# A change to a kernel

A Trainium2 kernel in raw Bass. Each change is traced through the code before it is run; then its result is given, and at the end why.

## The inputs

From the reference program:

~~~python
kernel_name = 'mk_adaln_ffn_d1_seqx_r4_5651e8'
_drawn_inputs = setup_inputs
def setup_inputs(seed: int=0):
    np.random.seed(seed)
    _w = jnp.asarray
    def _rec_inputs():
        import jax
        import jax.numpy as jnp
        _rk = jax.random.key(seed)
        x = 7.22e-05 + 1 * jax.random.normal(jax.random.fold_in(_rk, 1), (8, 512, 256), jnp.float32)
        _lenS = 512 - jax.random.randint(jax.random.fold_in(_rk, 7), (8,), 0, max(1, 512 // 4) + 1, jnp.int32)
        _lenS2 = 512 - jax.random.randint(jax.random.fold_in(_rk, 8), (8,), 0, max(1, 512 // 4) + 1, jnp.int32)
        cond_2048 = 0.997298 + 0.498944 * jax.random.normal(jax.random.fold_in(_rk, 11), (8, 512), jnp.float32)
        return (x, cond_2048)
    x, cond_2048 = _rec_inputs()
    def _L0_cond_setup():
        import jax, jax.numpy as jnp
        import numpy as np
        EPS_IN = 1e-05
        EPS_DM = 1e-08
        def _dcoef(weight, style):
            return jax.lax.rsqrt(jnp.einsum('oi,bi->bo', jnp.square(weight), jnp.square(style)) + EPS_DM)
        key = jax.random.key(seed)
        ks = jax.random.split(key, 7)
        B, S, H = (8, 256, 256)
        lim = 1.0 / np.sqrt(H)
        u = lambda k, shp: jax.random.uniform(k, shp, jnp.float32, -lim, lim)
        return {'x': jax.random.normal(ks[0], (B, S, H), jnp.float32), 'q_weight': u(ks[1], (H, H)), 'k_weight': u(ks[2], (H, H)), 'v_weight': u(ks[3], (H, H)), 'w_weight': u(ks[4], (H, H)), 'u_weight': u(ks[5], (H, H)), 'styles': jax.random.normal(ks[6], (B, 2 * H), jnp.float32) * 0.5 + 1.0, 'num_heads': 16}
    _L0_cond_all = _L0_cond_setup()
    _L0_cond_in = {k: v for k, v in _L0_cond_all.items() if k in ('q_weight', 'k_weight', 'v_weight', 'w_weight', 'u_weight')}
    del _L0_cond_all
    def _L0_ffn_setup():
        import jax, jax.numpy as jnp
        import numpy as np
        INT8_MAX = 127.0
        def _absmax_scale(x, axes):
            amax = jnp.max(jnp.abs(x), axis=axes, keepdims=True)
            return jnp.maximum(amax, 1e-12) / INT8_MAX
        key = jax.random.key(seed)
        k1, k2 = jax.random.split(key)
        lhs = jax.random.normal(k1, (4, 2048, 256), dtype=jnp.float32)
        rhs = jax.random.normal(k2, (256, 256), dtype=jnp.float32)
        return {'lhs': lhs, 'rhs': rhs}
    _L0_ffn_all = _L0_ffn_setup()
    _L0_ffn_in = {k: v for k, v in _L0_ffn_all.items() if k in ('rhs',)}
    del _L0_ffn_all
    return {'x': x, 'cond_2048': cond_2048, 'L0_cond_q_weight': _L0_cond_in['q_weight'], 'L0_cond_k_weight': _L0_cond_in['k_weight'], 'L0_cond_v_weight': _L0_cond_in['v_weight'], 'L0_cond_w_weight': _L0_cond_in['w_weight'], 'L0_cond_u_weight': _L0_cond_in['u_weight'], 'L0_ffn_rhs': _L0_ffn_in['rhs']}
def setup_inputs(seed=0):
    import zlib
    import numpy as np
    out = dict(_drawn_inputs(seed))
    spreads = {}
    factors = {}
    for name, (base, spread) in spreads.items():
        noise = np.random.default_rng([zlib.crc32(name.encode()), seed]).standard_normal(out[name].shape)
        drawn = base * np.exp(spread * noise) if base else spread * noise
        out[name] = jnp.asarray(drawn.astype(out[name].dtype))
    for name, factor in factors.items():
        out[name] = (out[name] * factor).astype(out[name].dtype)
    return out
~~~

## The kernel

This version passes the check below. Parts that the changes do not touch are left out, as marked.

~~~python
from contextlib import ExitStack
import concourse.bass as bass
from concourse import mybir
F32 = mybir.dt.float32
F32R = mybir.dt.float32r
BF16 = mybir.dt.bfloat16
I32 = mybir.dt.int32
ALU = mybir.AluOpType
ACT = mybir.ActivationFunctionType
AX = mybir.AxisListType
P = 128
INT8_MAX = 127.0
MAGIC = 1.5 * 2.0 ** 23
EPS_NORM, EPS_DEMOD, EPS_AMAX = 1e-5, 1e-8, 1e-12
# ... lines 15 to 22 left out
def step_fills(t, last):
# ... lines 24 to 42 left out
    ffn = [[("ffn", y, n)] if y >= 0 else [] for n in range(2)]
# ... lines 44 to 51 left out
def adaln_ffn_kernel(nc, x, cond, wq, wk, wv, ww, wu, rhs, out):
    B, S, H = x.shape
    NH, D = 16, H // 16
    KT = S // P
    HC = H // P
# ... lines 57 to 64 left out
    DV = 32
# ... lines 66 to 69 left out
    NW = 3
# ... lines 71 to 73 left out
    ORDER = [("cond", 0, 0), ("sums", 0, 0), ("xt", 0, 0), ("xt", 0, 1), ("sums", 0, 1), ("norms", 0, 0), ("fold", 0, 0),
# ... lines 75 to 81 left out
    USE = {key: n for n, key in enumerate(ORDER)}
# ... lines 83 to 86 left out
    with ctx:
        def sb(name, shape, dt=F32):
            return ctx.enter_context(nc.sbuf_tensor(name, shape, dt))
        def sem(name):
            return ctx.enter_context(nc.semaphore(name))
        ident = sb("ident", [P, P])
        ones = sb("ones", [P, P])
# ... lines 94 to 128 left out
        w_demod = sb("w_demod", [P, 2, HC, H])
# ... lines 130 to 137 left out
        o_raw = sb("o_raw", [P, S])
        den = sb("den", [P, S])
        den_t = sb("den_t", [P, S])
        inv_den = sb("inv_den", [P, S // DV, 2])
        inv_t = den_t
        HALF_S = S // 2
        o_n = sb("o_n", [P, 2, S])
# ... lines 145 to 148 left out
        y_q = sb("y_q", [P, KT, H])
        x_res = sb("x_res", [P, KT, H])
        res = sb("res", [P, KT, H])
        amax = sb("amax", [P, KT])
        y_scale = sb("y_scale", [P, 2, KT])
        y_inv = sb("y_inv", [P, KT])
        demod_rows = o_n[:, :, :].rearrange("p k h -> p (k h)")[0:B, 0:3 * H].rearrange(
            "b (m o) -> b m o", m=3)
        y_qt = sb("y_qt", [P, HC, S], BF16)
        y_int = sb("y_int", [P, KT, H], BF16)
        ident_b = sb("ident_b", [P, P], BF16)
# ... lines 160 to 165 left out
        scores = ctx.enter_context(nc.psum_tensor("scores", [P, 4, S], F32))
        o_acc = ctx.enter_context(nc.psum_tensor("o_acc", [P, S], F32))
        work = ctx.enter_context(nc.psum_tensor("work", [P, NW, S], F32))
        def first_bank(m):
            return scores[:, m, :] if m < 4 else o_acc[:, :]
        w_loaded = [sem(f"w_loaded{m}") for m in range(5)]
        rhs_loaded, cond_loaded = sem("rhs_loaded"), sem("cond_loaded")
        first_x = [sem(f"first_x{i}") for i in range(2)]
        rows_stored, rows_loaded, style_loaded = sem("rows_stored"), sem("rows_loaded"), sem("style_loaded")
        x_loaded, res_loaded, pool_stored = sem("x_loaded"), sem("res_loaded"), sem("pool_stored")
        stack_loaded = [sem(f"stack_loaded{g}") for g in range(HC)]
        shift_loaded = sem("shift_loaded")
        zero_loaded = [sem(f"zero_loaded{par}") for par in range(2)]
        pool_setup, const_ready = sem("pool_setup"), sem("const_ready")
        k_cleared = sem("k_cleared")
        q_cleared = [sem(f"q_cleared{par}") for par in range(2)]
        demod_summed, root_ready, demod_ready = sem("demod_summed"), sem("root_ready"), sem("demod_ready")
        weight_ready, w_sq_ready, rhs_ready = sem("weight_ready"), sem("w_sq_ready"), sem("rhs_ready")
        first_rows = sem("first_rows")
        cond_ready, split_hi, split_done = sem("cond_ready"), sem("split_hi"), sem("split_done")
        first_ready, first_hi, wu_ready, ww_ready = sem("first_ready"), sem("first_hi"), sem("wu_ready"), sem("ww_ready")
        cols_ready, demod_rows_ready = sem("cols_ready"), sem("demod_rows_ready")
        work_ready, work_freed = sem("work_ready"), sem("work_freed")
        wvs_ready, wd_ready = sem("wvs_ready"), sem("wd_ready")
        var_ready, rstd_ready, xn_ready, xt_ready = sem("var_ready"), sem("rstd_ready"), sem("xn_ready"), sem("xt_ready")
        hi_ready, low_ready, zero_stored = sem("hi_ready"), sem("low_ready"), sem("zero_stored")
        squares_ready, norms_summed, norms_ready = sem("squares_ready"), sem("norms_summed"), sem("norms_ready")
        flag_ready, fold_ready, v_ready = sem("flag_ready"), sem("fold_ready"), sem("v_ready")
        m_ready, m_freed = sem("m_ready"), sem("m_freed")
        shift_ready, last_stored = sem("shift_ready"), sem("last_stored")
        inverse_ready, demod_step = sem("inverse_ready"), sem("demod_step")
        st_ready, exp_done, pv_done, o_saved = sem("st_ready"), sem("exp_done"), sem("pv_done"), sem("o_saved")
        den_ready = sem("den_ready")
        o_normed, yq_ready, yqt_ready = sem("o_normed"), sem("yq_ready"), sem("yqt_ready")
# ... lines 200 to 205 stand in the diff
        block = ctx.enter_context(nc.Block())
        @block.sync
        def _(sp):
            def load_x(a):
                sp.dma_start(x_sb[:, :, :], x[a].rearrange("(k p) h -> p k h", p=P)).then_inc(x_loaded, 16)
                sp.dma_start(rows[:, 0, :], cond[a, 0:H].partition_broadcast(P)).then_inc(style_loaded, 16)
            def load_rows(a):
                sp.dma_start(rows[:, 1:4, :], rows_dram[a].partition_broadcast(P)).then_inc(rows_loaded, 16)
            def load_residual(z):
                sp.dma_start(x_res[:, :, :], x[z].rearrange("(k p) h -> p k h", p=P)).then_inc(res_loaded, 16)
            def wait(semaphore, value):
                sp.wait_ge(semaphore, value)
                sp.sem_inc(spare, 1)
            def zero_shift(par):
                for e in range(2):
                    sp.dma_start(q_stack[e * HALF + BIAS:e * HALF + ROWS, par, :, :].bitcast(F32), zero_dram[:, :, :]
# ... lines 222 to 233 left out
            def load_shift(a):
                wait(flag_ready, a + 1)
                small = sp.value_load(flag[0:1, 0:1], min_val=0, max_val=1)
                with sp.If(small == 1):
                    sp.sem_inc(shift_loaded, SHIFT)
# ... lines 239 to 249 left out
            sp.dma_start(x_sb[:, 0:2, :], first[:, 0:2, :]).then_inc(first_x[0], 16)
            sp.dma_start(rows[:, 0, :], cond[0, 0:H].partition_broadcast(P)).then_inc(style_loaded, 16)
            sp.dma_start(x_sb[:, 2:4, :], first[:, 2:4, :]).then_inc(first_x[1], 16)
            sp.wait_ge(w_loaded[WK], 16)
            sp.wait_ge(first_x[0], 16)
            for m, w in ((WV, wv), (WW, ww), (WU, wu)):
                sp.dma_start(w_nat[m], w.rearrange("(c p) i -> p c i", p=P)).then_inc(w_loaded[m], 16)
            sp.dma_start(rhs_nat, rhs.rearrange("(c p) o -> p c o", p=P)).then_inc(rhs_loaded, 16)
            sp.wait_ge(xt_ready, 2)
            load_x(1)
            sp.wait_ge(q_cleared[0], 1)
            load_stack(0, 0, 0)
            load_stack(0, 0, 1)
            sp.wait_ge(k_cleared, 1)
# ... lines 264 to 268 left out
            sp.wait_ge(demod_rows_ready, 1)
            sp.dma_start(rows_dram[:, :, :], demod_rows[:, :, :]).then_inc(rows_stored, 16)
            sp.wait_ge(q_cleared[1], 1)
            sp.wait_ge(k_cleared, 2)
            sp.wait_ge(zero_stored, 16)
            for t in range(B):
# ... lines 275 to 278 left out
                if y >= 0:
                    wait(res_added, 2 * y)
                    load_residual(y)
                if a < B:
                    if t == 0:
                        wait(rows_stored, 16)
                    wait(v_ready, a * KT)
                    wait(wd_ready, a)
                    load_rows(a)
                    if a + 1 < B:
                        wait(work_ready, USE[("xt", a, 1)] + 1)
                        load_x(a + 1)
                    for n in range(4):
                        for part in range(2):
                            load_stack(a, n, part)
                    load_shift(a)
            for z in (B - 2, B - 1):
# ... lines 296 to 304 stand in the diff
            sp.wait_ge(last_stored, 32)
            sp.wait_ge(pool_stored, 16 * (B - 1))
        @block.gpsimd
        def _(pool):
            nc.gpsimd.memset(ident[:, :], 0.0).then_inc(pool_setup, 1)
            pool.wait_ge(pool_setup, 1)
            nc.gpsimd.affine_select(out=ident[:, :], in_=ident[:, :], compare_op=ALU.not_equal, fill=1.0, base=0,
                                    pattern=[[-1, P]], channel_multiplier=1).then_inc(const_ready, 1)
            nc.gpsimd.memset(half[:, :], -0.5).then_inc(pool_setup, 1)
            nc.gpsimd.memset(ones[:, :], 1.0).then_inc(const_ready, 1)
            nc.gpsimd.memset(zero_rows, 0.0).then_inc(pool_setup, 1)
            pool.wait_ge(const_ready, 1)
            nc.gpsimd.tensor_copy(ident_b[:, :], ident[:, :]).then_inc(unit_ready, 1)
# ... lines 318 to 329 left out
            def demodulation():
# ... lines 331 to 335 left out
                nc.gpsimd.tensor_tensor(square, root, root, ALU.mult).then_inc(demod_step, 1)
                pool.wait_ge(demod_step, 1)
                nc.gpsimd.tensor_tensor(square, square, demod_sum[:, some, :], ALU.mult).then_inc(demod_step, 1)
                pool.wait_ge(demod_step, 2)
                nc.gpsimd.tensor_scalar(square, square, -0.5, 1.5, ALU.mult, ALU.add).then_inc(demod_step, 1)
                pool.wait_ge(demod_step, 3)
                nc.gpsimd.tensor_tensor(root, root, square, ALU.mult).then_inc(demod_step, 1)
                pool.wait_ge(demod_step, 4)
                nc.gpsimd.tensor_tensor(v_demod, v_demod, cond_t[:, HC:2 * HC, :], ALU.mult).then_inc(demod_ready, 1)
# ... lines 345 to 347 left out
            def scale_values(a):
                for c in range(HC):
                    last = nc.gpsimd.tensor_scalar(wv_scaled[:, c, :], wv_nat[:, c, :], cols[:, a, 2 + c:3 + c],
                                                   None, ALU.mult)
                last.then_inc(wvs_ready, 1)
            def demodulate_output(b):
# ... lines 354 to 356 left out
                    pool.wait_ge(rows_loaded, b * 16)
                for c in range(HC):
                    last = nc.gpsimd.tensor_tensor(w_demod[:, b % 2, c, :], ww_t[:, c, :], rows[:, 2, :], ALU.mult)
                last.then_inc(wd_ready, 1)
            def square(a, n):
                pool.wait_ge(hi_ready, a * 4 + (n + 1))
                nc.gpsimd.tensor_tensor(squares[:, n, :], parts[:, n, 0, :], parts[:, n, 0, :], ALU.mult
# ... lines 364 to 371 stand in the diff
            def store(z):
                pool.wait_ge(res_added, z * 2 + 2)
                pool.sem_inc(spare, 1)
                nc.gpsimd.dma_start(out[z].rearrange("(k p) h -> p k h", p=P), res[:, :, :]).then_inc(pool_stored, 16)
            inverse_root(0)
            square(0, 0)
# ... lines 378 to 385 left out
            for t in range(B):
                a, y = t + 1, t - 2
                if y >= 0:
                    pool.wait_ge(work_ready, USE[("y", y, 1)] + 1)
# ... lines 390 to 405 left out
        def _(act):
# ... lines 407 to 415 left out
            def rounded(m, dst, done):
                nc.scalar.activation(dst, first_bank(m).rearrange("p (c o) -> p c o", c=HC), ACT.Copy).then_inc(done, 1)
            def roots(chunks, done):
                act.wait_ge(demod_summed, done)
                nc.scalar.activation(demod[:, chunks, :], demod_sum[:, chunks, :], ACT.Sqrt).then_inc(root_ready, 1)
            def first_features(c):
                use = USE[("xt", 0, c)]
                act.wait_ge(work_ready, use + 1)
                nc.scalar.activation(x_t[:, 0, c, :], work[:, use % NW, :], ACT.Copy).then_inc(first_hi, 1)
# ... lines 425 to 437 left out
            def high_part(a, n):
# ... lines 439 to 443 left out
                else:
                    use = USE[("k" if n % 2 else "q", a, n // 2)]
                    bank = work[:, use % NW, :]
                    act.wait_ge(work_ready, use + 1)
                    act.wait_ge(stack_loaded[n // 2], a * STACK)
                scale = cols[:, a, n // 2:n // 2 + 1] if n % 2 == 0 else 1.0
                nc.scalar.activation(parts[:, n, 0, :], bank, ACT.Copy, scale=scale).then_inc(hi_ready, 1)
# ... lines 451 to 455 left out
            def exponentials(r):
                for u in (2 * r, 2 * r + 1):
                    act.wait_ge(st_ready, u + 1)
                    if u % 2 == 0 and r >= RING:
                        act.wait_ge(pv_done, r - RING + 1)
                    pair = 2 * (u % 2)
                    nc.scalar.activation(probs[:, r % RING, pair:pair + 2, :], scores[:, pair:pair + 2, :],
                                         ACT.Exp).then_inc(exp_done, 1)
            def save_first(pair):
                act.wait_ge(pv_done, KT * (2 * pair + 1))
                if pair > 0:
                    act.wait_ge(o_normed, pair)
                nc.scalar.activation(o_raw[:, :], o_acc[:, :], ACT.Copy, scale=in_half[:, 0:1])
                nc.scalar.activation(den[:, :], o_acc[:, :], ACT.Copy, scale=in_half[:, 1:2]).then_inc(o_saved, 1)
# ... lines 470 to 485 left out
            act.wait_ge(work_ready, use + 1)
# ... lines 487 to 491 left out
            for t in range(B):
                a = t + 1
                for i in range(SUPER):
                    exponentials(t * ROUNDS + 2 * i)
                    if i in (2, 6):
                        save_first(2 * t + i // 4)
                    exponentials(t * ROUNDS + 2 * i + 1)
                    if a < B:
                        if i == 3:
                            high_part(a, 0)
                            high_part(a, 1)
# ... lines 503 to 513 stand in the diff
            def link(instruction):
                instruction.then_inc(dve_step, 1)
                chain.count += 1
                dve.wait_ge(dve_step, chain.count)
            def ready(*key):
                use = USE[key]
                assert use == taken.count, key
                taken.count += 1
                dve.wait_ge(work_ready, use + 1)
                return work[:, use % NW, :]
            def split(hi, lo, value):
                link(nc.vector.tensor_copy(hi, value))
                link(nc.vector.tensor_tensor(lo, value, hi, ALU.subtract))
# ... lines 527 to 531 left out
            def measure():
# ... lines 533 to 539 left out
                nc.vector.tensor_scalar(var_eps[:, :], mv[:, :, 1], EPS_NORM, None, ALU.add).then_inc(var_ready, 1)
# ... lines 541 to 546 left out
            def features(a, c):
                split(x_t[:, 0, c, :], x_t[:, 1, c, :], ready("xt", a, c))
                dve.sem_inc(work_freed, 1)
                dve.sem_inc(xt_ready, 1)
            def low_part(a, n):
# ... lines 552 to 561 left out
                if a > 0:
                    dve.wait_ge(low_ready, a * 4 + (n + 1))
                    dve.sem_inc(work_freed, 1)
            def skip_matrix(a):
                bank = ready("fold", a, 0).rearrange("p (c o) -> p c o", c=HC)
                split(vs_w[:, 0, :, H:2 * H], vs_w[:, 1, :, H:2 * H], bank)
                dve.sem_inc(work_freed, 1)
                dve.sem_inc(fold_ready, 1)
            def v_and_skip(b, k):
# ... lines 571 to 581 left out
                dve.wait_ge(v_ready, b * KT + (k + 1))
                dve.sem_inc(work_freed, 1)
# ... lines 584 to 587 left out
            def bound_flag(a):
                link(nc.vector.tensor_copy(norm_row[:, :], ready("norms", a, 0)[0:1, 0:P]))
                dve.sem_inc(work_freed, 1)
# ... lines 591 to 599 left out
            def row_shift(a):
# ... lines 601 to 605 left out
                with dve.Else():
                    for k in range(KT):
                        for h in range(NH):
                            n = k * NH + h
                            dve.wait_ge(m_ready, a * M_USES + (n + 1))
                            nc.vector.reduce_max(row_max[:, k, h:h + 1], work[:, n % NW, :], AX.X).then_inc(m_freed, 1)
# ... lines 612 to 620 left out
            def add_second(pair):
                dve.wait_ge(pv_done, KT * (2 * pair + 2))
                dve.wait_ge(o_saved, 2 * pair + 1)
                nc.vector.scalar_tensor_tensor(den[:, :], o_acc[:, :], in_half[:, 0:1], den[:, :], ALU.mult, ALU.add
                                               ).then_inc(den_ready, 1)
                nc.vector.scalar_tensor_tensor(o_raw[:, :], o_acc[:, :], in_half[:, 1:2], o_raw[:, :], ALU.mult, ALU.add
                                               ).then_inc(o_saved, 1)
            def invert(pair):
                dve.wait_ge(den_ready, pair + 1)
                link(nc.vector.transpose(den_t[:, :], den[:, :]))
                by_half = den_t[:, :].rearrange("p (b e d) -> p b e d", e=2, d=D)
                for e in range(2):
                    last = nc.vector.reciprocal(inv_den[:, :, 1 - e], by_half[:, :, e, 0])
                link(last)
                link(nc.vector.transpose(inv_t[:, :].rearrange("p (b e d) -> p b e d", e=2, d=D),
                                         inv_den[:, :, :].unsqueeze(3).broadcast_to([P, S // DV, 2, D])))
            def normalise(pair):
# ... lines 638 to 650 stand in the diff
                    dve.wait_ge(product_t, i + 1)
                    bank = work[:, USE[("y", z, i)] % NW, :]
                else:
                    bank = ready("y", z, i)
                link(nc.vector.tensor_tensor(y_q[:, two, :], bank.rearrange("p (k o) -> p k o", k=2),
                                             skip[:, z % 2, two, :], ALU.add))
                if z < B - 1:
                    dve.sem_inc(work_freed, 1)
            def quantise(z, i):
                two = slice(2 * i, 2 * i + 2)
                y, scale = y_q[:, two, :], y_scale[:, z % 2, two]
# ... lines 662 to 681 stand in the diff
                                             ALU.max))
                dve.sem_inc(yqt_ready, 1)
                dve.sem_inc(work_freed, 1)
# ... lines 685 to 703 stand in the diff
                dve.sem_inc(work_freed, 1)
                link(nc.vector.tensor_reduce(rhs_amax[:, :], rhs_t[:, :, :], AX.X, ALU.max, apply_absolute_value=True))
                link(nc.vector.tensor_scalar(rhs_scale[:, :], rhs_amax[:, :], EPS_AMAX, 1.0 / INT8_MAX,
                                             ALU.max, ALU.mult))
                link(nc.vector.reciprocal(rhs_inv[:, :], rhs_scale[:, :]))
                for c in range(HC):
                    link(nc.vector.tensor_scalar(rhs_t[:, c, :], rhs_t[:, c, :], rhs_inv[:, c:c + 1], -INT8_MAX,
                                                 ALU.mult, ALU.max))
                link(nc.vector.tensor_scalar(rhs_t[:, :, :], rhs_t[:, :, :], INT8_MAX, MAGIC, ALU.min, ALU.add))
                for c in range(HC):
                    last = nc.vector.tensor_scalar(rhs_diag[:, c, :], ident[:, :], rhs_scale[:, c:c + 1], None, ALU.mult)
                last.then_inc(rhs_ready, 1)
            def right_integers():
                nc.vector.tensor_scalar(rhs_q[:, :, :], ready("rhs", 0, 1).rearrange("p (c o) -> p c o", c=HC), MAGIC,
                                        None, ALU.subtract).then_inc(work_freed, 1)
            def right_scales():
                nc.vector.tensor_copy(rhs_scale_row[:, :], ready("rhs", 0, 2)[:, 0:H]).then_inc(work_freed, 1)
# ... lines 721 to 732 left out
            dve.sem_inc(work_freed, 1)
            nc.vector.tensor_tensor(cond_sq[:, :, :], cond_t[:, :, :], cond_t[:, :, :], ALU.mult).then_inc(cond_ready, 1)
            def rest(m, hi, lo, done):
                dve.wait_ge(split_hi, done)
                nc.vector.tensor_tensor(lo, first_bank(m).rearrange("p (c o) -> p c o", c=HC), hi, ALU.subtract
                                        ).then_inc(split_done, 1)
            def sums(i, chunks):
# ... lines 740 to 743 left out
                dve.sem_inc(work_freed, 1)
# ... lines 745 to 747 left out
            for i in range(2):
                two = slice(2 * i, 2 * i + 2)
# ... lines 750 to 758 left out
            nc.vector.tensor_scalar(var_eps[:, :], mv[:, :, 1], EPS_NORM, None, ALU.add).then_inc(var_ready, 1)
# ... lines 760 to 769 left out
            nc.vector.scalar_tensor_tensor(cols[:, :, 0:2].rearrange("p b c -> p c b"), demod[:, 0:HC, :], float(D) ** -0.5,
                                           demod[:, HC:2 * HC, :], ALU.mult, ALU.mult).then_inc(cols_ready, 1)
            for c in range(HC):
# ... lines 773 to 775 left out
                dve.sem_inc(work_freed, 1)
# ... lines 777 to 784 left out
            nc.vector.reciprocal(demod[:, other_chunks, :], demod[:, other_chunks, :]).then_inc(inverse_ready, 1)
# ... lines 786 to 797 left out
            dve.sem_inc(work_freed, 1)
# ... lines 799 to 801 left out
            dve.sem_inc(work_freed, 1)
            link(nc.vector.tensor_copy(demod_rows[:, 2, :], ready("rows", 0, 1)[0:B, 0:H]))
            dve.sem_inc(work_freed, 1)
# ... lines 805 to 809 left out
            dve.sem_inc(work_freed, 1)
            link(nc.vector.tensor_copy(rows[:, 3, :], ready("row", 0, 1)[:, 0:H]))
            dve.sem_inc(work_freed, 1)
            dve.sem_inc(first_rows, 1)
            for t in range(B):
# ... lines 815 to 820 left out
                else:
# ... lines 822 to 825 left out
                    normalise(2 * z + 1)
                v_and_skip(t, 3)
                if t == B - 1:
                    integers(y, 1)
                    add_skip(z, 0)
                    product(y, 0)
                    product(y, 1)
                    quantise(z, 0)
                    add_skip(z, 1)
                    add_second(2 * t)
                    invert(2 * t)
                    normalise(2 * t)
                    quantise(z, 1)
                    integers(z, 0)
# ... lines 840 to 845 stand in the diff
                features(a, 1)
                if y >= 0:
                    integers(y, 1)
                if a + 1 < B:
                    modulate(a + 1)
                    measure()
                if z >= 0:
                    add_skip(z, 0)
                if y >= 0:
                    product(y, 0)
                if z >= 0:
                    quantise(z, 0)
# ... lines 858 to 867 left out
                if z >= 0:
                    add_skip(z, 1)
                normalise(2 * t)
                if y >= 0:
                    product(y, 1)
                if t == 0:
                    right_integers()
                if z >= 0:
                    quantise(z, 1)
                skip_matrix(a)
                largest_norms(a)
                bound_flag(a)
                v_and_skip(a, 0)
                if t == 0:
                    right_scales()
# ... lines 883 to 898 stand in the diff
                return nc.tensor.transpose(dst, src, ident[0:rows, 0:rows])
            def claim(*key):
                use = USE[key]
                if use >= NW:
                    pe.wait_ge(work_freed, use - NW + 1)
                return work[:, use % NW, :]
            def scores_of(r):
                t, g, kt = r // ROUNDS, r % ROUNDS // KT, r % KT
# ... lines 907 to 922 left out
            def values_of(r):
                t, g, kt = r // ROUNDS, r % ROUNDS // KT, r % KT
                if g == 0:
                    pe.wait_ge(v_ready, t * KT + kt + 1)
                if kt == 0 and r > 0:
                    pe.wait_ge(o_saved, r // KT)
# ... lines 929 to 932 left out
                last.then_inc(pv_done, 1)
            def x_transposed(a, c):
# ... lines 935 to 939 left out
                last.then_inc(work_ready, 1)
            def projected(kind, a, g):
# ... lines 942 to 944 left out
                if a == 0:
# ... lines 946 to 949 left out
                    bank, done = scores[:, 2 * g + m, :], first_ready
                else:
                    bank, done = claim(kind, a, g), work_ready
# ... lines 953 to 956 left out
                last.then_inc(done, 1)
            def skip_matrix(a):
# ... lines 959 to 966 left out
                last.then_inc(work_ready, 1)
            def values(b, k):
# ... lines 969 to 975 left out
                last.then_inc(work_ready, 1)
# ... lines 977 to 983 left out
            def norms_transposed(a):
                pe.wait_ge(norms_ready, a + 1)
                bank = work[:, USE[("norms", a, 0)] % NW, :]
                transpose(bank[0:1, 0:P], norm_max[:, :]).then_inc(work_ready, 1)
            def row_maxima(a, uses_done):
# ... lines 989 to 993 left out
                with pe.Else():
                    pe.wait_ge(work_freed, uses_done)
                    for g in range(HC):
                        pe.wait_ge(stack_loaded[g], a * STACK + STACK)
                    for k in range(KT):
                        for h in range(NH):
                            n = k * NH + h
                            if n >= NW:
                                pe.wait_ge(m_freed, a * M_USES + (n - NW + 1))
                            rows_of = slice(h // NP * HALF, h // NP * HALF + BIAS)
                            nc.tensor.matmul(work[:, n % NW, :], q_stack[rows_of, a % 2, h % NP, k * P:(k + 1) * P],
                                             k_stack[rows_of, a % 2, h % NP, :], start=True, stop=True
                                             ).then_inc(m_ready, 1)
                    pe.wait_ge(m_freed, a * M_USES + (M_USES - 1))
                    for k in range(KT):
                        last = transpose(work[0:NH, 0, k * P:(k + 1) * P], row_max[:, k, :])
# ... lines 1010 to 1021 stand in the diff
                    pe.wait_ge(wd_ready, z + 1)
                bank = claim("y", z, i)
                for k in range(2):
                    tok = slice((2 * i + k) * P, (2 * i + k + 1) * P)
                    for c in range(HC):
# ... lines 1027 to 1070 stand in the diff
                for kc in range(HC):
                    for c in range(HC):
                        last = transpose(bank[:, c * H + kc * P:c * H + (kc + 1) * P],
                                         rhs_nat[:, kc, c * P:(c + 1) * P])
                last.then_inc(work_ready, 1)
            def right_integers():
                pe.wait_ge(rhs_ready, 1)
                bank = claim("rhs", 0, 1)
# ... lines 1079 to 1082 left out
                last.then_inc(work_ready, 1)
            def right_scales():
                bank = claim("rhs", 0, 2)
# ... lines 1086 to 1088 left out
                last.then_inc(work_ready, 1)
# ... lines 1090 to 1154 left out
            def rows_of_first():
                pe.wait_ge(demod_rows_ready, 1)
                bank = claim("row", 0, 0)
                nc.tensor.matmul(bank[:, :], first_batch[:, :], demod_rows[:, 0:2, :].rearrange("b m o -> b (m o)"),
                                 start=True, stop=True).then_inc(work_ready, 1)
                bank = claim("row", 0, 1)
                nc.tensor.matmul(bank[:, 0:H], first_batch[:, :], demod_rows[:, 2, :],
                                 start=True, stop=True).then_inc(work_ready, 1)
            def keep_clock(bank, n):
                for _ in range(n):
                    nc.tensor.matmul(bank[:, 0:P], ones[:, :], ident[:, :], start=True, stop=True)
# ... lines 1166 to 1171 left out
            last.then_inc(work_ready, 1)
# ... lines 1173 to 1196 left out
            summed(bank, WK, 1).then_inc(work_ready, 1)
# ... lines 1198 to 1208 left out
            summed(bank, WU, 2).then_inc(work_ready, 1)
            projected("q", 0, 1)
            projected("k", 0, 1)
            pe.wait_ge(work_freed, USE[("norms", 0, 0)] - NW + 1)
# ... lines 1213 to 1217 left out
            for n, ms in enumerate(((WV, WW), (WU,))):
                bank = claim("rows", 0, n)
# ... lines 1220 to 1222 left out
                last.then_inc(work_ready, 1)
            row_maxima(0, PROLOGUE_USES)
            for t in range(B):
                for i in range(SUPER):
                    r = t * ROUNDS + 2 * i
                    scores_of(r)
                    if r > 0:
                        values_of(r - 2)
                        values_of(r - 1)
                    scores_of(r + 1)
# ... lines 1233 to 1251 stand in the diff
    import numpy as _np
    import concourse.bacc as _bacc
    from concourse import mybir as _mybir
    from concourse.bass_utils import run_bass_kernel_spmd as _run
    nc = _bacc.Bacc("TRN2", target_bir_lowering=False, num_devices=1)
    arrays, args = {}, []
    for name in _INS:
# ... lines 1259 to 1266 left out
~~~

## The check

Each version is built for the chip and then run in the instruction-level simulator with its race detector on. The run must end, and the outputs must be finite and agree with the reference within bounds. A version can fail by a data race, a semaphore race, a deadlock, NaN or inf, wrong values, a read of memory that it has not written, or a refusal by the build. The simulator fills memory that was never written with NaN and refuses most reads of bytes that still belong to an earlier tile.

## Change 1, to the kernel above

~~~diff
--- before.py
+++ after.py
@@ -200,6 +200,8 @@
         last_normed = sem("last_normed")
         res_ready, res_added = sem("res_ready"), sem("res_added")
         last_added, integers_t, product_t = sem("last_added"), sem("integers_t"), sem("product_t")
+        first_normed, last_inv, last_scaled = sem("first_normed"), sem("last_inv"), sem("last_scaled")
+        last_clipped, last_copied = sem("last_clipped"), sem("last_copied")
         dve_step = sem("dve_step")
         unit_ready, half_ready = sem("unit_ready"), sem("half_ready")
         spare = sem("spare")
@@ -296,9 +298,8 @@
                 wait(res_added, 2 * z)
                 load_residual(z)
             for i in range(2):
-                if i == 0:
-                    sp.wait_ge(res_added, 2 * (B - 1) + 1)
-                else:
+                sp.wait_ge(res_added, 2 * (B - 1) + 1 + i)
+                if i == 1:
                     sp.wait_ge(last_added, 1)
                 sp.dma_start(out[B - 1, 2 * i * P:2 * (i + 1) * P, :].rearrange("(k p) h -> p k h", p=P),
                              res[:, 2 * i:2 * i + 2, :]).then_inc(last_stored, 16)
@@ -364,8 +365,8 @@
                                         ).then_inc(squares_ready, 1)
             def add_residual(z):
                 pool.wait_ge(res_loaded, z * 16 + 16)
-                for i in range(1 if z == B - 1 else 2):
-                    two = slice(2 * i, 2 * i + 2)
+                for i in range(2):
+                    two = slice(2 * i, 2 * i + 2) if z < B - 1 or i == 0 else slice(2, 3)
                     pool.wait_ge(res_ready, z * 2 + (i + 1))
                     nc.gpsimd.tensor_tensor(res[:, two, :], res[:, two, :], x_res[:, two, :], ALU.add
                                             ).then_inc(res_added, 1)
@@ -503,11 +504,20 @@
                         if i == 4:
                             high_part(a, 2)
                             high_part(a, 3)
-            for i in range(2):
-                act.wait_ge(integers_t, i + 1)
-                nc.scalar.activation(y_qt[:, :, 2 * i * P:2 * (i + 1) * P],
-                                     scores[:, 2 + i, :].rearrange("p (c t) -> p c t", c=HC), ACT.Copy, bias=-MAGIC
-                                     ).then_inc(yqt_ready, 1)
+            def last_scales(i):
+                for k in (2 * i, 2 * i + 1):
+                    act.wait_ge(last_inv, i + 1)
+                    nc.scalar.activation(y_q[:, k, :], y_q[:, k, :], ACT.Copy, scale=y_inv[:, k:k + 1], bias=MAGIC
+                                         ).then_inc(last_scaled, 1)
+            def last_integers(k):
+                act.wait_ge(integers_t, k + 1)
+                nc.scalar.activation(y_qt[:, :, k * P:(k + 1) * P],
+                                     scores[:, 2 + k // 2, k % 2 * H:(k % 2 + 1) * H].rearrange("p (c t) -> p c t", c=HC),
+                                     ACT.Copy, bias=-MAGIC).then_inc(last_copied, 1)
+            last_scales(0)
+            last_scales(1)
+            for k in range(KT):
+                last_integers(k)
         @block.vector
         def _(dve):
             chain, taken = Tally(), Tally()
@@ -638,13 +648,26 @@
                 if pair == 0:
                     dve.wait_ge(rows_stored, 16)
                 dve.wait_ge(o_saved, 2 * pair + 2)
-                if pair < 2 * B - 1:
-                    nc.vector.tensor_tensor(o_n[:, pair % 2, :], o_raw[:, :], inv_t[:, :], ALU.mult).then_inc(o_normed, 1)
-                else:
-                    for i in range(2):
-                        tokens = slice(i * HALF_S, (i + 1) * HALF_S)
-                        nc.vector.tensor_tensor(o_n[:, pair % 2, tokens], o_raw[:, tokens], inv_t[:, tokens], ALU.mult
-                                                ).then_inc(last_normed, 1)
+                nc.vector.tensor_tensor(o_n[:, pair % 2, :], o_raw[:, :], inv_t[:, :], ALU.mult).then_inc(o_normed, 1)
+            def invert_one(src, e):
+                link(nc.vector.transpose(den_t[:, :], src))
+                by_half = den_t[:, :].rearrange("p (b e d) -> p b e d", e=2, d=D)
+                nc.vector.memset(inv_den[:, :, e], 0.0)
+                link(nc.vector.reciprocal(inv_den[:, :, 1 - e], by_half[:, :, e, 0]))
+                link(nc.vector.transpose(inv_t[:, :].rearrange("p (b e d) -> p b e d", e=2, d=D),
+                                         inv_den[:, :, :].unsqueeze(3).broadcast_to([P, S // DV, 2, D])))
+            def last_pair_first():
+                dve.wait_ge(o_saved, 2 * (2 * B - 1) + 1)
+                invert_one(den[:, :], 1)
+                nc.vector.tensor_tensor(o_n[:, 1, :], o_raw[:, :], inv_t[:, :], ALU.mult).then_inc(first_normed, 1)
+            def last_pair_second():
+                dve.wait_ge(pv_done, KT * 4 * B)
+                dve.wait_ge(first_normed, 1)
+                invert_one(o_acc[:, :], 0)
+                for i in range(2):
+                    tokens = slice(i * HALF_S, (i + 1) * HALF_S)
+                    nc.vector.tensor_tensor(o_raw[:, tokens], o_acc[:, tokens], inv_t[:, tokens], ALU.mult
+                                            ).then_inc(last_normed, 1)
             def add_skip(z, i):
                 two = slice(2 * i, 2 * i + 2)
                 if z == B - 1:
@@ -662,20 +685,28 @@
                 link(nc.vector.tensor_reduce(amax[:, two], y, AX.X, ALU.max, apply_absolute_value=True))
                 link(nc.vector.tensor_scalar(scale, amax[:, two], EPS_AMAX, 1.0 / INT8_MAX, ALU.max, ALU.mult))
                 link(nc.vector.reciprocal(y_inv[:, two], scale))
-                if z < B - 1:
-                    for k in range(2):
-                        last = nc.vector.tensor_scalar(y_q[:, 2 * i + k, :], y[:, k, :], y_inv[:, 2 * i + k:2 * i + k + 1],
-                                                       MAGIC, ALU.mult, ALU.add)
-                    link(last)
-                    nc.vector.tensor_scalar(y_int[:, two, :], y, MAGIC, INT8_MAX, ALU.subtract, ALU.min
-                                            ).then_inc(yq_ready, 1)
-                    return
                 for k in range(2):
                     last = nc.vector.tensor_scalar(y_q[:, 2 * i + k, :], y[:, k, :], y_inv[:, 2 * i + k:2 * i + k + 1],
-                                                   -INT8_MAX, ALU.mult, ALU.max)
+                                                   MAGIC, ALU.mult, ALU.add)
                 link(last)
-                nc.vector.tensor_scalar(y_q[:, two, :], y_q[:, two, :], INT8_MAX, MAGIC, ALU.min, ALU.add
+                nc.vector.tensor_scalar(y_int[:, two, :], y, MAGIC, INT8_MAX, ALU.subtract, ALU.min
                                         ).then_inc(yq_ready, 1)
+            def last_scales(i):
+                two = slice(2 * i, 2 * i + 2)
+                y, scale = y_q[:, two, :], y_scale[:, 1, two]
+                link(nc.vector.tensor_reduce(amax[:, two], y, AX.X, ALU.max, apply_absolute_value=True))
+                link(nc.vector.tensor_scalar(scale, amax[:, two], EPS_AMAX, 1.0 / INT8_MAX, ALU.max, ALU.mult))
+                nc.vector.reciprocal(y_inv[:, two], scale).then_inc(last_inv, 1)
+            def last_clipped_at(k):
+                dve.wait_ge(last_scaled, k + 1)
+                nc.vector.tensor_scalar(y_q[:, k, :], y_q[:, k, :], MAGIC - INT8_MAX, MAGIC + INT8_MAX, ALU.max, ALU.min
+                                        ).then_inc(last_clipped, 1)
+            def last_product(k):
+                if k == 0:
+                    dve.wait_ge(pool_stored, 16 * (B - 1))
+                dve.wait_ge(product_t, 2 + k + 1)
+                return nc.vector.scalar_tensor_tensor(res[:, k, :], scores[:, k // 2, k % 2 * H:(k % 2 + 1) * H],
+                                                      y_scale[:, 1, k:k + 1], rhs_scale_row[:, :], ALU.mult, ALU.mult)
             def integers(z, i):
                 link(nc.vector.tensor_scalar(y_qt[:, :, 2 * i * P:2 * (i + 1) * P],
                                              ready("yqt", z, i).rearrange("p (c t) -> p c t", c=HC), -INT8_MAX, None,
@@ -685,19 +716,14 @@
             def product(z, i):
                 if i == 0 and z > 0:
                     dve.wait_ge(pool_stored, z * 16)
-                if z == B - 1:
-                    dve.wait_ge(product_t, 2 + i + 1)
-                    bank = scores[:, i, :]
-                else:
-                    bank = ready("ffn", z, i)
+                bank = ready("ffn", z, i)
                 for k in range(2):
                     q = 2 * i + k
                     last = nc.vector.scalar_tensor_tensor(res[:, q, :], bank[:, k * H:(k + 1) * H],
                                                           y_scale[:, z % 2, q:q + 1], rhs_scale_row[:, :],
                                                           ALU.mult, ALU.mult)
                 link(last)
-                if z < B - 1:
-                    dve.sem_inc(work_freed, 1)
+                dve.sem_inc(work_freed, 1)
                 dve.sem_inc(res_ready, 1)
             def right_features():
                 link(nc.vector.tensor_copy(rhs_t[:, :, :], ready("rhs", 0, 0).rearrange("p (c k) -> p c k", c=HC)))
@@ -840,6 +866,7 @@
                     integers(z, 1)
                     product(z, 0)
                     product(z, 1)
+                    last_pair_first()
                     taken.count += 2
                     break
                 features(a, 0)
@@ -883,16 +910,23 @@
                 if z >= 0:
                     integers(z, 0)
                 row_shift(a)
-            add_second(2 * B - 1)
-            invert(2 * B - 1)
-            normalise(2 * B - 1)
-            for i in range(2):
-                add_skip(B - 1, i)
-                quantise(B - 1, i)
-            product(B - 1, 0)
-            product(B - 1, 1)
+            last_pair_second()
+            add_skip(B - 1, 0)
+            last_scales(0)
+            add_skip(B - 1, 1)
+            last_clipped_at(0)
+            last_clipped_at(1)
+            last_scales(1)
+            last_clipped_at(2)
+            last_clipped_at(3)
+            last_product(0)
+            link(last_product(1))
+            dve.sem_inc(res_ready, 1)
+            link(last_product(2))
+            dve.sem_inc(res_ready, 1)
+            link(last_product(3))
             dve.wait_ge(res_loaded, 16 * B)
-            nc.vector.tensor_tensor(res[:, 2:4, :], res[:, 2:4, :], x_res[:, 2:4, :], ALU.add).then_inc(last_added, 1)
+            nc.vector.tensor_tensor(res[:, 3, :], res[:, 3, :], x_res[:, 3, :], ALU.add).then_inc(last_added, 1)
         @block.tensor
         def _(pe):
             def transpose(dst, src, rows=P):
@@ -1010,12 +1044,6 @@
                     last.then_inc(m_ready, 1)
                     pe.wait_ge(m_freed, a * M_USES + M_USES)
                 pe.nop()
-            def transpose_pair(bank, src, i, done):
-                for c in range(HC):
-                    for k in range(2):
-                        last = transpose(bank[:, (2 * c + k) * P:(2 * c + k + 1) * P],
-                                         src[:, 2 * i + k, c * P:(c + 1) * P])
-                last.then_inc(done, 1)
             def output(z, i):
                 pe.wait_ge(o_normed, 2 * z + 2)
                 if i == 0:
@@ -1027,44 +1055,57 @@
                         last = nc.tensor.matmul(bank[:, k * H:(k + 1) * H], o_n[:, c, tok], w_demod[:, z % 2, c, :],
                                                 start=(c == 0), stop=(c == HC - 1))
                 last.then_inc(work_ready, 1)
-            def last_output(z, i, c):
-                if c == 0:
+            def last_output(z, i, stage):
+                if stage == 0:
                     pe.wait_ge(o_normed, 2 * z + 1)
                     pe.wait_ge(wd_ready, z + 1)
                     bank = claim("y", z, i)
                 else:
+                    bank = work[:, USE[("y", z, i)] % NW, :]
+                if stage == 1:
+                    pe.wait_ge(first_normed, 1)
+                if stage == 2:
                     pe.wait_ge(last_normed, i + 1)
-                    bank = work[:, USE[("y", z, i)] % NW, :]
                 for k in range(2):
                     tok = slice((2 * i + k) * P, (2 * i + k + 1) * P)
-                    last = nc.tensor.matmul(bank[:, k * H:(k + 1) * H], o_n[:, c, tok], w_demod[:, z % 2, c, :],
-                                            start=(c == 0 and k == 0), stop=(c == HC - 1 and k == 1))
-                last.then_inc(work_ready if c == 0 else product_t, 1)
+                    src = o_raw[:, tok] if stage == 2 else o_n[:, stage, tok]
+                    last = nc.tensor.matmul(bank[:, k * H:(k + 1) * H], src, w_demod[:, z % 2, min(stage, 1), :],
+                                            start=(stage == 0 and k == 0), stop=(stage == 2 and k == 1))
+                if stage == 0:
+                    last.then_inc(work_ready, 1)
+                elif stage == 2:
+                    last.then_inc(product_t, 1)
             def quantised_transposed(z, i):
                 pe.wait_ge(yq_ready, z * 2 + (i + 1))
-                if z == B - 1:
-                    transpose_pair(scores[:, 2 + i, :], y_q, i, integers_t)
-                else:
-                    pe.wait_ge(unit_ready, 1)
-                    bank = claim("yqt", z, i)
-                    for c in range(HC):
-                        for k in range(2):
-                            last = nc.tensor.matmul(bank[:, (2 * c + k) * P:(2 * c + k + 1) * P],
-                                                    y_int[:, 2 * i + k, c * P:(c + 1) * P], ident_b[:, :],
-                                                    start=True, stop=True)
-                    last.then_inc(work_ready, 1)
+                pe.wait_ge(unit_ready, 1)
+                bank = claim("yqt", z, i)
+                for c in range(HC):
+                    for k in range(2):
+                        last = nc.tensor.matmul(bank[:, (2 * c + k) * P:(2 * c + k + 1) * P],
+                                                y_int[:, 2 * i + k, c * P:(c + 1) * P], ident_b[:, :],
+                                                start=True, stop=True)
+                last.then_inc(work_ready, 1)
+            def last_transposed(k):
+                pe.wait_ge(last_clipped, k + 1)
+                for c in range(HC):
+                    last = transpose(scores[:, 2 + k // 2, (k % 2 * HC + c) * P:(k % 2 * HC + c + 1) * P],
+                                     y_q[:, k, c * P:(c + 1) * P])
+                last.then_inc(integers_t, 1)
+            def last_int_product(k):
+                pe.wait_ge(last_copied, k + 1)
+                for c in range(HC):
+                    last = nc.tensor.matmul(scores[:, k // 2, k % 2 * H:(k % 2 + 1) * H], y_qt[:, c, k * P:(k + 1) * P],
+                                            rhs_q[:, c, :], start=(c == 0), stop=(c == HC - 1))
+                last.then_inc(product_t, 1)
             def int_product(z, i):
                 pe.wait_ge(yqt_ready, z * 2 + (i + 1))
-                if z == B - 1:
-                    bank, done = scores[:, i, :], product_t
-                else:
-                    bank, done = claim("ffn", z, i), work_ready
+                bank = claim("ffn", z, i)
                 for k in range(2):
                     tok = slice((2 * i + k) * P, (2 * i + k + 1) * P)
                     for c in range(HC):
                         last = nc.tensor.matmul(bank[:, k * H:(k + 1) * H], y_qt[:, c, tok], rhs_q[:, c, :],
                                                 start=(c == 0), stop=(c == HC - 1))
-                last.then_inc(done, 1)
+                last.then_inc(work_ready, 1)
             def right_features():
                 pe.wait_ge(rhs_loaded, 16)
                 bank = claim("rhs", 0, 0)
@@ -1233,19 +1274,20 @@
                     fill(t, i)
             values_of(B * ROUNDS - 2)
             values_of(B * ROUNDS - 1)
-            def keep_busy(n):
-                for _ in range(n):
-                    nc.tensor.matmul(o_acc[:, 0:P], ones[:, :], ident[:, :], start=True, stop=True)
             z = B - 1
-            keep_clock(scores[:, 0, :], 12)
             last_output(z, 0, 1)
             last_output(z, 1, 1)
-            keep_busy(10)
-            quantised_transposed(z, 0)
-            keep_busy(7)
-            quantised_transposed(z, 1)
-            int_product(z, 0)
-            int_product(z, 1)
+            keep_clock(scores[:, 0, :], 6)
+            last_output(z, 0, 2)
+            last_output(z, 1, 2)
+            keep_clock(scores[:, 0, :], 12)
+            last_transposed(0)
+            last_transposed(1)
+            keep_clock(scores[:, 0, :], 4)
+            last_transposed(2)
+            last_transposed(3)
+            for k in range(KT):
+                last_int_product(k)
 _INS = ['x', 'cond_2048', 'L0_cond_q_weight', 'L0_cond_k_weight', 'L0_cond_v_weight', 'L0_cond_w_weight',
         'L0_cond_u_weight', 'L0_ffn_rhs']
 def kernel(**inputs):
~~~

### Trace

1. Hunks in order.
 - Semaphores: adds first_normed, last_inv, last_scaled, last_clipped, last_copied.
 - sync tail: waits res_added 15 and 16 (B=8), plus last_added for the second half.
 - pool add_residual(7): the second trip now covers only res[:,2].
 - ACT tail: scales y_q in place per token block, then copies quarters of scores banks 2 and 3 into y_qt.
 - DVE: normalise loses its last-pair branch; invert_one, last_pair_first and last_pair_second are new; quantise/product lose their z=7 branches; last_scales, last_clipped_at and last_product are new.
 - DVE loop and tail: calls to the new functions.
 - PE: last_output has three stages; last_transposed(k) and last_int_product(k) work on half banks; keep_busy on o_acc is gone and keep_clock writes scores bank 0.

2. Could last_pair_first deadlock? It waits `o_saved >= 2*(2*B-1)+1` = 31. Fifteen pairs give 30, and save_first(15) gives 31. That needs pv_done 124 and o_normed 15. normalise(14) supplies the latter earlier on DVE. PE reaches values_of(123) at t=7, i=6, with earlier fills needing DVE work placed before this call. values_of(124) waits o_saved 31, which ACT supplies. No cycle appears.

3. Is the split normalisation right? save_first stores o_raw = o_acc·in_half[0] and den = o_acc·in_half[1]. invert_one(den,1) takes reciprocals of half 1 into inv_den[:,:,0] and zeros inv_den[:,:,1]. After the transpose, lanes of half 0 hold 1/den and the others hold 0, so o_n[:,1] carries the first group only. The second call reads o_acc raw with e=0: half 0 holds denominators, half 1 values, and o_raw becomes zero in half 0. The in_half definition is left out; the names and the mirror use in add_second fit. Stage 1 plus stage 2 sum to the old product.

4. Ordering inside invert_one: memset and reciprocal write disjoint columns, and only the reciprocal is linked. VectorE's queue is strict FIFO, and the old invert likewise linked only its second writer. inv_t aliases den_t, but each step reading den_t is linked before it is overwritten. last_pair_second waits first_normed 1 before overwriting inv_t and o_raw; `pv_done >= KT*4*B` = 128 covers o_acc.

5. Could o_n[:,1] be overwritten while output(6) reads it? add_skip(6,1) on DVE has already waited for work_ready of y(6,1), after all those matmuls. PE's stage 1 waits first_normed; stage 2 waits last_normed 1 or 2, matching token halves 0:256 and 256:512.

6. Accumulation in y(7,i): stage 0, k=0 has start, clearing the bank's bits; k=1 overwrites clear bits; stages 1 and 2 add. keep_clock writes scores bank 0, not a work bank. The sum stays intact.

7. product_t: stage 2 gives 1 and 2, the integer products 3 to 6. add_skip waits 1, 2; last_product(k) waits 3+k. All increments are PE's, in program order. Counts agree.

8. Quantisation: ACT waits last_inv i+1 and writes y_q[:,k]; DVE clips after last_scaled k+1; PE transposes after last_clipped k+1. DVE's add_skip(7,1) writes y_q[:,2:4] while ACT holds 0:2, so they are disjoint. Clipping at MAGIC±127 after rounding gives the same integers. ACT fuses the multiply-add, which can only move ties. Copy with pointer scale and with immediate bias are both forms the kernel already uses.

9. Layout: last_transposed puts block c at (k%2·2+c)·128, and ACT reads k%2·256 as "(c t)". For k=3: columns 256..511 of bank 3 into y_qt[:,:,384:512]. Consistent.

10. Residual: res_ready reaches 14 from z=0..6, then 15 after res 0 and 1, then 16 after res 2. Pool adds [0:2] and [2:3], DVE adds block 3. Sync's waits of 15, then 16 with last_added, cover every block. `pool_stored >= 112` protects the res overwrite.

11. Now PSUM banks, not bytes. The old int_product wrote both halves of scores[:,i,:] before its one increment, so DVE read a finished bank. The new one writes `scores[:, k // 2, k % 2 * H:(k % 2 + 1) * H]` and increments per k. Trip k=0 writes bank 0, columns 0..255, product_t=3, and DVE's last_product(0) begins reading bank 0. Trip k=1 waits only `last_copied >= 2`, then writes bank 0, columns 256..511. Does anything make it wait for last_product(0)? last_copied comes from ACT, which waits only integers_t; neither depends on that read. Nothing orders the pair.

12. Can they overlap in time? ACT copies of 256 elements follow one another at a few hundred ns, near the time of one two-matmul product plus its signal. So matmul k=1 and DVE's read of k=0 fall close together. The same holds for k=2 and 3 in bank 1. The Trainium skill states that a TensorE write and a VectorE read in one bank and quadrant collide, even on disjoint columns, and that hardware does not arbitrate. All 128 partitions are used, so all quadrants match.

13. Transposes share the pattern: last_transposed(1) writes bank 2 while ACT's last_integers(0) needs only integers_t 1. ACT first runs last_scales(1), started by last_inv 2, which DVE issues after both clips; this gives time but no wait on PE's second transpose. Bank 3 is similar. These are possible rather than likely overlaps.

14. Other banks: DVE reads o_acc while PE writes only scores bank 0 or work; add_skip(7,0) reads a different work bank from stage 2's second trip. These are clean.

15. Weighing: values, counts and liveness trace through. The fault is the half-bank sharing, met first at bank 0 between last_product(0) and last_int_product(1), with banks 2 and 3 also lacking an order. Bytes are disjoint, so a detector looking only at bytes would let it through; that is the main doubt. The forecast is a PSUM bank conflict.

Verdict before the run: it fails with a data race (chance of passing: 44 in 100).

### Result

The version failed with a data race.

~~~text
PsumBankConflict: PSUM bank conflict (core 0): Activation READ(scores) and the earlier PE WRITE(scores) both use PSUM bank 2, partitions 0-31, and nothing orders them: the earlier instruction is PE instruction #1836 and engine Activation is only synchronized with PE instructions through #1834.
Prior Instruction I-8306 :  PE Matmult out=[dt.float32@scores_set+1408:[[2048, 128], [1, 128]]] in=[dt.float32@ident_set:[[128, 128], [1, 128]], dt.float32@y_q_set+384:[[1024, 128], [1, 128]]] start_tensor_calc=True stop_tensor_calc=True is_transpose=True tile_size=(128, 128) tile_position=(0, 0)  update:S[integers_t]++1
Current Instruction I-1776 : ACT Activation wait:S[integers_t]>=1 out=[dt.bfloat16@y_qt_set:[[1024, 128], [512, 2], [1, 128]]] in=[dt.float32@scores_set+1024:[[2048, 128], [1, 256]], -12582912, 1, 0] func=ActivationFunctionType.Copy  update:S[last_copied]++1
~~~

## Trying a fix

Step 13 found it: PE #1836 is last_transposed(1), c=1 (element 1408 = bank 2, column 384), while ACT's last_integers(0) waits only integers_t >= 1. Step 11's banks 0 and 1 share the slip. One bank per block supplies the separation without coarser waits; keep_clock must avoid bank 0.

~~~diff
--- before.py
+++ after.py
@@ -513,5 +513,5 @@
                 act.wait_ge(integers_t, k + 1)
                 nc.scalar.activation(y_qt[:, :, k * P:(k + 1) * P],
-                                     scores[:, 2 + k // 2, k % 2 * H:(k % 2 + 1) * H].rearrange("p (c t) -> p c t", c=HC),
+                                     scores[:, k, 0:H].rearrange("p (c t) -> p c t", c=HC),
                                      ACT.Copy, bias=-MAGIC).then_inc(last_copied, 1)
             last_scales(0)
@@ -706,5 +706,5 @@
                     dve.wait_ge(pool_stored, 16 * (B - 1))
                 dve.wait_ge(product_t, 2 + k + 1)
-                return nc.vector.scalar_tensor_tensor(res[:, k, :], scores[:, k // 2, k % 2 * H:(k % 2 + 1) * H],
+                return nc.vector.scalar_tensor_tensor(res[:, k, :], scores[:, k, 0:H],
                                                       y_scale[:, 1, k:k + 1], rhs_scale_row[:, :], ALU.mult, ALU.mult)
             def integers(z, i):
@@ -1089,5 +1089,5 @@
                 pe.wait_ge(last_clipped, k + 1)
                 for c in range(HC):
-                    last = transpose(scores[:, 2 + k // 2, (k % 2 * HC + c) * P:(k % 2 * HC + c + 1) * P],
+                    last = transpose(scores[:, k, c * P:(c + 1) * P],
                                      y_q[:, k, c * P:(c + 1) * P])
                 last.then_inc(integers_t, 1)
@@ -1095,5 +1095,5 @@
                 pe.wait_ge(last_copied, k + 1)
                 for c in range(HC):
-                    last = nc.tensor.matmul(scores[:, k // 2, k % 2 * H:(k % 2 + 1) * H], y_qt[:, c, k * P:(k + 1) * P],
+                    last = nc.tensor.matmul(scores[:, k, 0:H], y_qt[:, c, k * P:(k + 1) * P],
                                             rhs_q[:, c, :], start=(c == 0), stop=(c == HC - 1))
                 last.then_inc(product_t, 1)
@@ -1284,5 +1284,5 @@
             last_transposed(0)
             last_transposed(1)
-            keep_clock(scores[:, 0, :], 4)
+            keep_clock(scores[:, 2, :], 4)
             last_transposed(2)
             last_transposed(3)
~~~

Bank k now passes from PE's transposes to ACT by integers_t, back to PE by last_copied, and to DVE by product_t; neighbouring blocks use other banks. Counts and space stay as they were. The keep_clock before last_transposed(2) writes bank 2 ahead of its data, so block 0 survives. The product overwrites transposed columns only after ACT's copy. A second fault further down the tail, unseen so far, is the main risk. Chance of passing: 88 in 100.

The patched version passed the check.

The pass confirms that one scores bank per block, with the last `keep_clock` call moved to bank 2, clears the reported conflict; the patched version was not run on a chip. Only that call has to avoid bank 0: the two earlier ones still write it, ahead of `last_transposed(0)`. The patch cures the fault by separation, adds no wait and keeps the per-block signals. It gives up no part of the change. The move of `keep_clock` to bank 2 was not tested alone.

## Why change 1 failed

The deciding rule is in the Trainium skill on PSUM and in the message: two engines may not use one bank and 32-partition quadrant at once, whatever the columns. In the passing kernel `transpose_pair` filled both halves before one increment, and the copy took the whole bank.

A chip would be harmed when the accesses overlap: the skill states a collision error and wrong data for the reader. Whether they do overlap was not measured.

The trace in hindsight. Steps 11 and 13 decided it: separate increments per half bank leave PE's next write unordered with a reader of the other half, and step 13 has the reported pair.

Step 15 is false in "met first at bank 0": the report came at bank 2, from the transpose and copy. Its doubt, "a detector looking only at bytes would let it through", is settled: the check goes by bank.

Step 3 rested on the left-out `in_half`, and step 14's different work banks on the left-out `ORDER`. The patched version's pass is consistent with both.

To carry over. When one signal per PSUM bank is split into signals per half bank, check that the writer's next half either is ordered against another engine's read of the previous half or goes to another bank or quadrant; disjoint columns in one bank and quadrant still collide when the accesses overlap in time.
